# Third layer-norm/Wx chunk taken out of the shared AUX schedule and run in the tail on its own banks, with the first of the two remaining chunks given new slots

A Trainium2 kernel in raw Bass, reviewed for correctness before it was run.

## The reference

~~~python
import numpy as np
import jax
import jax.numpy as jnp
def _softmax(x, axis=-1):
    return jax.nn.softmax(x, axis=axis)
def _gelu(x):
    return jax.nn.gelu(x, approximate=True)
def _silu(x):
    return jax.nn.silu(x)
def _sigmoid(x):
    return jax.nn.sigmoid(x)
def _layernorm(x, axis=-1, eps=1e-05):
    m = jnp.mean(x, axis=axis, keepdims=True)
    v = jnp.var(x, axis=axis, keepdims=True)
    return (x - m) / jnp.sqrt(v + eps)
def _scatter_add(tgt, idx, src, axis=0):
    return tgt.at[idx].add(src)
def _segment_sum(src, seg, n):
    return jax.ops.segment_sum(src, seg, n)
kernel_name = 'mk_conv_attn_hybrid_d2_conv_nchw128_r2_171883'
def setup_inputs(seed: int=0):
    np.random.seed(seed)
    _w = jnp.asarray
    def _rec_inputs():
        import jax
        import jax.numpy as jnp
        _gk = jax.random.key(seed)
        x = -0.0005207 + 1.001 * jax.random.normal(jax.random.fold_in(_gk, 1), (4, 64, 32, 32), jnp.float32)
        return x
    x = _rec_inputs()
    def _L0_conv_setup():
        import jax, jax.numpy as jnp
        import numpy as np
        B, C, H, W = (4, 64, 32, 32)
        MEDIA_C = 32
        key = jax.random.key(seed)
        ks = jax.random.split(key, 5)
        return {'x': jax.random.normal(ks[0], (B, C, H, W), dtype=jnp.float32), 'wq': jax.random.normal(ks[1], (MEDIA_C, C), dtype=jnp.float32) * (1.0 / np.sqrt(C)), 'wk': jax.random.normal(ks[2], (MEDIA_C, C), dtype=jnp.float32) * (1.0 / np.sqrt(C)), 'wv': jax.random.normal(ks[3], (MEDIA_C, C), dtype=jnp.float32) * (1.0 / np.sqrt(C)), 'wo': jax.random.normal(ks[4], (C, MEDIA_C), dtype=jnp.float32) * (1.0 / np.sqrt(MEDIA_C))}
    _L0_conv_all = _L0_conv_setup()
    _L0_conv_in = {k: v for k, v in _L0_conv_all.items() if k in ('wq', 'wk', 'wv', 'wo')}
    del _L0_conv_all
    def _L1_attn_setup():
        import jax, jax.numpy as jnp
        import numpy as np
        NEG_INF = -1e+30
        key = jax.random.key(seed)
        ks = jax.random.split(key, 5)
        B, N, D, H = (4, 1024, 64, 8)
        scale = 0.02
        return {'x': jax.random.normal(ks[0], (B, N, D), dtype=jnp.float32), 'Wq': jax.random.normal(ks[1], (D, D * H), dtype=jnp.float32) * scale, 'Wk': jax.random.normal(ks[2], (D, D * H), dtype=jnp.float32) * scale, 'Wv': jax.random.normal(ks[3], (D, D * H), dtype=jnp.float32) * scale, 'Wo': jax.random.normal(ks[4], (D * H, D), dtype=jnp.float32) * scale}
    _L1_attn_all = _L1_attn_setup()
    _L1_attn_in = {k: v for k, v in _L1_attn_all.items() if k in ('Wq', 'Wk', 'Wv', 'Wo')}
    del _L1_attn_all
    def _L1_ffn_setup():
        import jax, jax.numpy as jnp
        import numpy as np
        BN_EPS = 1e-05
        key = jax.random.key(seed)
        k1, k2, k3 = jax.random.split(key, 3)
        B, T, I, H = (32, 1024, 64, 64)
        x = jax.random.normal(k1, (B, T, I), dtype=jnp.float32)
        W = jax.random.normal(k2, (H, I), dtype=jnp.float32) * (1.0 / np.sqrt(I))
        V = jnp.linalg.qr(jax.random.normal(k3, (H, H), dtype=jnp.float32))[0]
        gamma = jnp.ones((H,), dtype=jnp.float32)
        beta = jnp.zeros((H,), dtype=jnp.float32)
        return {'x': x, 'W': W, 'V': V, 'gamma': gamma, 'beta': beta}
    _L1_ffn_all = _L1_ffn_setup()
    _L1_ffn_in = {k: v for k, v in _L1_ffn_all.items() if k in ('W', 'V', 'gamma', 'beta')}
    del _L1_ffn_all
    return {'x': x, 'L0_conv_wq': _L0_conv_in['wq'], 'L0_conv_wk': _L0_conv_in['wk'], 'L0_conv_wv': _L0_conv_in['wv'], 'L0_conv_wo': _L0_conv_in['wo'], 'L1_attn_Wq': _L1_attn_in['Wq'], 'L1_attn_Wk': _L1_attn_in['Wk'], 'L1_attn_Wv': _L1_attn_in['Wv'], 'L1_attn_Wo': _L1_attn_in['Wo'], 'L1_ffn_W': _L1_ffn_in['W'], 'L1_ffn_V': _L1_ffn_in['V'], 'L1_ffn_gamma': _L1_ffn_in['gamma'], 'L1_ffn_beta': _L1_ffn_in['beta']}
def reference(x, L0_conv_wq, L0_conv_wk, L0_conv_wv, L0_conv_wo, L1_attn_Wq, L1_attn_Wk, L1_attn_Wv, L1_attn_Wo, L1_ffn_W, L1_ffn_V, L1_ffn_gamma, L1_ffn_beta):
    import jax
    import jax.numpy as jnp
    def _L0_conv_ref(x, wq, wk, wv, wo):
        import jax, jax.numpy as jnp
        import numpy as np
        B, C, H, W = (4, 64, 32, 32)
        MEDIA_C = 32
        b, c, h, w = x.shape
        n = h * w
        xf = x.reshape(b, c, n)
        q = jnp.einsum('mc,bcn->bmn', wq, xf)
        k = jnp.einsum('mc,bcn->bmn', wk, xf)
        v = jnp.einsum('mc,bcn->bmn', wv, xf)
        att = jnp.einsum('bmi,bmj->bij', k, q)
        att = jax.nn.softmax(att, axis=2)
        agg = jnp.einsum('bij,bmj->bmi', att, v)
        out = x + jnp.einsum('cm,bmn->bcn', wo, agg).reshape(b, c, h, w)
        return out
    def _L1_attn_ref(x, Wq, Wk, Wv, Wo):
        import jax, jax.numpy as jnp
        import numpy as np
        NEG_INF = -1e+30
        B, N, D = x.shape
        H = Wq.shape[1] // D
        q = (x @ Wq).reshape(B, N, H, D).transpose(0, 2, 1, 3)
        k = (x @ Wk).reshape(B, N, H, D).transpose(0, 2, 1, 3)
        v = (x @ Wv).reshape(B, N, H, D).transpose(0, 2, 1, 3)
        scores = jnp.einsum('bhqd,bhkd->bhqk', q, k) / D ** 0.5
        causal = jnp.triu(jnp.ones((N, N), dtype=bool), k=1)
        scores = jnp.where(causal[None, None], NEG_INF, scores)
        attn = jax.nn.softmax(scores, axis=-1)
        out = jnp.einsum('bhqk,bhkd->bhqd', attn, v)
        out = out.transpose(0, 2, 1, 3).reshape(B, N, H * D)
        return out @ Wo
    def _L1_ffn_ref(x, W, V, gamma, beta):
        import jax, jax.numpy as jnp
        import numpy as np
        BN_EPS = 1e-05
        B, T, H = (x.shape[0], x.shape[1], W.shape[0])
        Wx = jnp.einsum('bti,hi->bth', x, W)
        flat = Wx.reshape(B * T, H)
        mean = jnp.mean(flat, axis=0)
        var = jnp.var(flat, axis=0)
        Wx = ((flat - mean) * jax.lax.rsqrt(var + BN_EPS) * gamma + beta).reshape(B, T, H)
        Vt = V.T
        def step(yt, wx_t):
            yt = jax.nn.sigmoid(wx_t + yt @ Vt)
            return (yt, yt)
        y0 = jnp.zeros((B, H), dtype=Wx.dtype)
        _, ys = jax.lax.scan(step, y0, jnp.swapaxes(Wx, 0, 1))
        return jnp.swapaxes(ys, 0, 1)
    def _gn(v, G=32, eps=1e-05):
        B_, C_, H_, W_ = v.shape
        g = v.reshape(B_, G, C_ // G, H_, W_)
        m = jnp.mean(g, axis=(2, 3, 4), keepdims=True)
        s = jnp.var(g, axis=(2, 3, 4), keepdims=True)
        return ((g - m) / jnp.sqrt(s + eps)).reshape(v.shape)
    def _ln_c(v, eps=1e-06):
        m = jnp.mean(v, axis=1, keepdims=True)
        s = jnp.var(v, axis=1, keepdims=True)
        return (v - m) / jnp.sqrt(s + eps)
    def _ln_t(v, eps=1e-05):
        m = jnp.mean(v, axis=-1, keepdims=True)
        s = jnp.var(v, axis=-1, keepdims=True)
        return (v - m) / jnp.sqrt(s + eps)
    def _to_tokens(v):
        B_, C_, H_, W_ = v.shape
        return v.reshape(B_, C_, H_ * W_).transpose(0, 2, 1)
    def _from_tokens(t, like):
        B_, C_, H_, W_ = like.shape
        return t.transpose(0, 2, 1).reshape(B_, C_, H_, W_)
    x = _L0_conv_ref(x, L0_conv_wq, L0_conv_wk, L0_conv_wv, L0_conv_wo)
    t = _to_tokens(x)
    t = t + _L1_attn_ref(_ln_t(t), L1_attn_Wq, L1_attn_Wk, L1_attn_Wv, L1_attn_Wo)
    t = t + _L1_ffn_ref(_ln_t(t), L1_ffn_W, L1_ffn_V, L1_ffn_gamma, L1_ffn_beta)
    x = _from_tokens(t, x)
    return x
_drawn_inputs = setup_inputs
def setup_inputs(seed=0):
    import zlib
    import numpy as np
    out = dict(_drawn_inputs(seed))
    spreads = {'L1_ffn_gamma': (1.0, 0.6), 'L1_ffn_beta': (0.0, 0.569)}
    factors = {'L1_attn_Wq': 8.0, 'L1_attn_Wk': 8.0, 'L1_attn_Wv': 8.0, 'L1_attn_Wo': 8.0}
    for name, (base, spread) in spreads.items():
        noise = np.random.default_rng([zlib.crc32(name.encode()), seed]).standard_normal(out[name].shape)
        drawn = base * np.exp(spread * noise) if base else spread * noise
        out[name] = jnp.asarray(drawn.astype(out[name].dtype))
    for name, factor in factors.items():
        out[name] = (out[name] * factor).astype(out[name].dtype)
    return out
~~~

## The kernel before

This version passed the check below.

Parts that the change does not touch are left out, as marked.

~~~python
import concourse.bass as bass
from concourse import mybir
from contextlib import ExitStack
B, C, N = 4, 64, 1024
MC = 32
H, D = 8, 64
P = 128
NT = N // P
CW = 512
NC = N // CW
TPC = CW // P
HEADS = B * H
PO = C + 1
CONV_ITEMS, ATTN_ITEMS = NT * NC, 9
PAIRS = H // 2
UNITS = B + B * PAIRS
ITEMS = B * CONV_ITEMS + B * H * ATTN_ITEMS
HALVES = B * NC + B * H * NC
ST_RING, MX_RING, P_RING, E_RING, Q_RING, S_RING = 3, 2, 10, 10, 3, 4
LAG = 6
CONV_WHOLE, ATTN_WHOLE = 4, 6
LN_EPS = 1e-5
HALF_SWEEPS = 5
FULL_SWEEPS = 5
RESIDUAL_LIMIT = 2.0 ** -19
K_IDENT, K_AVG, K_MASK_T, K_MASK_R = 0, 128, 256, 384
CONST_COLS = 512
NEG = -1e30
ATTN_RUNS = [
# ... lines 30 to 39 left out
SPLIT_ITEM = 2
ATTN_ITEM_OF_HALF = (2, 8)
ATTN_MAXES = [
# ... lines 43 to 50 left out
    ([(7, 4, 4, 0)], 4, 29, 1),
]
ATTN_MAX_COLS = 32
CONV_PREP = list(range(-12, 4))
ATTN_PREP = [-22 + 2 * (k // 2) for k in range(2 * ATTN_ITEMS)]
ATTN_PREP_1 = [-21 + 2 * (k // 2) for k in range(2 * ATTN_ITEMS)]
PROJECTIONS = ((False, 0), (True, 0), (True, 1), (False, 1))
PROJECT_SLOTS = (-19, -17, -15, -10)
CONV_MAXT_SLOTS, CONV_VALUES_SLOT, CONV_VALUES_SLOT_0 = (-4, 4), -2, 2
QUERY_SLOTS, QUERY_SLOTS_1 = (-30, -26), (-25, -23)
ATTN_MAXT_SLOT, ATTN_VALUES_SLOTS = -4, (-2, 2)
FIRST_SLOT = -12
LN1_GROUPS = ((0, 1), (1, 2), (2, B))
LN1_SLOT, LN1_PACE = (22, 66, 96), (0, 1, 2)
LN1_STEP_SLOTS = ((24, 25, 26), (75, 77, 79), (129, 131, 133))
LN1_APPLY_SLOT = (27, 81, 148, 220)
KEY_SLOTS = ((32, 34), (90, 94), (154, 158), (226, 230))
MATRIX_SLOTS = (8, 10, 24, 26)
LN3_SLOT = (143, 215, 287)
LN3_PAIR_SLOT = 233
LN3_THIRD_SLOT = 305
LN3_TRANSPOSE_SLOTS, WX_SLOTS = (248, 256, 350), (252, 262, 352)
LAST_STATS_SLOT = 346
def first_slot(v):
    return CONV_ITEMS * v if v < B else CONV_ITEMS * B + 2 * ATTN_ITEMS * (v - B)
def unit_of(i):
    return i // CONV_ITEMS if i < CONV_ITEMS * B else B + (i - CONV_ITEMS * B) // (2 * ATTN_ITEMS)
def batch_of(v):
    return v if v < B else (v - B) // PAIRS
def runs_of(i):
    n = i - first_slot(unit_of(i))
    return [(n % NT, n // NT * TPC, TPC, 0)] if unit_of(i) < B else ATTN_RUNS[n // 2]
def value_runs(i):
    v = unit_of(i)
    n = (i - first_slot(v)) // 2
    if v < B or n not in (SPLIT_ITEM, SPLIT_ITEM + 1):
        return [(i, run) for run in runs_of(i)]
    if n == SPLIT_ITEM:
        return [(i, runs_of(i)[0])]
    return [(i - 2, runs_of(i - 2)[1])] + [(i, run) for run in runs_of(i)]
def last_turn(i):
    v = unit_of(i)
    return i + 2 if v >= B and (i - first_slot(v)) // 2 == SPLIT_ITEM else i
# ... lines 94 to 101 left out
CLOSED_BY = [(v, c, 0, first_slot(v) + NT * (c + 1) - 1) for v in range(B) for c in range(NC)] \
# ... lines 103 to 109 left out
PREPS = sorted((g, v, k) for v in range(UNITS) for k, g in enumerate(prep_slots(v)))
AUXES = sorted(
# ... lines 112 to 122 left out
    + [(g, 3, "keys", 2 * b + c) for b in range(B) for c, g in enumerate(KEY_SLOTS[b])]
    + [(g, 4, "ln3_transpose", k) for k, g in enumerate(LN3_TRANSPOSE_SLOTS)]
    + [(g, 4, "wx", k) for k, g in enumerate(WX_SLOTS)]
)
def preps_at(g):
# ... lines 128 to 144 left out
def build(nc, x_cm, x_tm, conv_w, conv_vo, attn_w, ffn, gb, const, out):
    f32, f16, bf16, i32 = mybir.dt.float32, mybir.dt.float16, mybir.dt.bfloat16, mybir.dt.int32
    ALU, ACT, AX = mybir.AluOpType, mybir.ActivationFunctionType, mybir.AxisListType.X
    SCALE = float(D) ** -0.5
    ctx = ExitStack()
    with ctx:
        def sb(name, shape, dt=f32):
            return ctx.enter_context(nc.sbuf_tensor(name, shape, dt))
        def sem(name):
            return ctx.enter_context(nc.semaphore(name))
# ... lines 155 to 164 left out
        wo = aw[:, 3]
        ffn_w = sb("ffn_weights", [P, 2, P])
        gbt = sb("gamma_beta", [P, 2])
        cst = sb("constants", [P, CONST_COLS])
# ... lines 169 to 207 left out
        xh = sb("ln_out", [P, NT, 2, C])
        xh3 = sb("ln3_tokens", [P, NT * B * C])
        xh3T = sb("ln3_channels", [P, 2 * N])
        t2T = sb("tokens_channels", [P, 2 * CW])
        wx = xc[:, 2 * N:4 * N]
        wx_raw = xc[:, 0:2 * N]
        wx16 = sb("wx_fp16", [P, 2 * N], f16)
        v16 = sb("v_fp16", [P, P], f16)
# ... lines 216 to 219 left out
        zsw = x16[:].bitcast(f32).rearrange("p (k c) -> p k c", k=4)
        bst = sb("bn_stats", [P, 8, 6])
        bmv = sb("bn_mean_var", [P, 2])
        bwk = sb("bn_scratch", [P, 8])
# ... lines 224 to 228 left out
        diff = x16[:].bitcast(f32)
        outt = xh3T
        banks = [ctx.enter_context(nc.psum_tensor(f"bank{i}", [P, CW], f32)) for i in range(8)]
        ST, MX, OT, AUX = banks[0:3], banks[3:5], banks[5:7], banks[7]
        LN_BANKS, WX_BANKS, BN_BANK = (MX[0], OT[1]), (ST[2], AUX), OT[0]
        V_BANKS = [MX[0], MX[1], OT[1], OT[0]]
        T2_BANKS = [ST[0], ST[1], OT[1], MX[1]]
        FLAG_BANK, SEQ_BANK = MX[0], MX[1]
        HW = CW // 2
# ... lines 238 to 264 left out
        s_rstd1 = sem("ln_rstd_ready")
        s_values = sem("values_accumulated")
        s_recip = sem("reciprocal")
        s_scaled = sem("outputs_scaled")
        s_added = sem("outputs_added")
        s_chain = sem("dve_chain")
        s_pool_chain = sem("pool_chain")
        s_xt = sem("ln_out_ready")
        s_xs = sem("attn_keys_split_dma")
        s_rstd3 = sem("ln3_rstd_ready")
        s_l3 = sem("ln3_ready")
        s_l3t = sem("ln3_third_batch_ready")
        s_tr = sem("ln3_transposes_in_psum")
        s_trc = sem("ln3_transposes_copied")
        s_t2 = sem("token_transposes_in_psum")
        s_t2c = sem("token_transposes_copied")
        s_wxp = sem("wx_in_psum")
        s_bn1 = sem("bn_means_local")
        s_bn2 = sem("bn_averages_in_psum")
        s_bn3 = sem("bn_averages_read")
        s_bn5 = sem("bn_affine_ready")
        s_wx = sem("wx_ready")
        s_wx16 = sem("wx16_ready")
        s_v = sem("sweep_products")
        s_z = sem("sweep_pre_activations")
        s_y = sem("sweep_chunks")
        s_df = sem("last_step_chunks")
        s_dm = sem("last_step_max_ready")
        s_dmt = sem("last_step_max_transposed")
        s_flag = sem("flag_ready")
        s_sv = sem("sequential_products")
        s_sz = sem("sequential_pre_activations")
        s_sy = sem("sequential_steps")
        s_out = sem("out_added")
        s_store = sem("out_stored")
        block = ctx.enter_context(nc.Block())
        CHAIN = [0]
        OPENED = set()
        LAST_SLOT = ITEMS + LAG
        FIRST_BANKS = ST[0], ST[1], ST[2], OT[1]
        def chunk(y, k):
            return y[:, k // 2, 1 + (k % 2) * CW:1 + (k % 2 + 1) * CW]
        def of_heads(t, r):
# ... lines 308 to 316 left out
        def wx_parts(k):
            if k < 3:
                return [(slice(k * CW, (k + 1) * CW), wx_raw[:, k * CW:(k + 1) * CW])]
            return [(slice(k * CW + h * HW, k * CW + (h + 1) * HW), WX_BANKS[h][:, 0:HW]) for h in range(2)]
        def pe_split_product(o, stationary, moving):
            nc.tensor.matmul(o, stationary[0], moving[0], start=True, stop=False)
            return nc.tensor.matmul(o, stationary[1], moving[1], start=False, stop=True)
        def pe_conv_prep(m):
            _, v, k = PREPS[m]
            if m >= MX_RING:
                nc.tensor.wait_ge(s_prep_used, m - MX_RING + 1)
            o, q = MX[m % MX_RING], q_hi[v % Q_RING]
            t, part = k // NC, k % NC
            if (t, part) in ((0, 0), (0, 1), (TPC, 0)):
# ... lines 331 to 335 left out
            nc.tensor.matmul(o[:], q[:, t * P:(t + 1) * P], cxs[:, v * N + part * CW:v * N + (part + 1) * CW],
                             start=True, stop=True).then_inc(s_prep, 1)
        def pe_max_masks(m):
            _, v, k = PREPS[m]
            nc.tensor.wait_ge(s_prep_used, m + 2 - MX_RING)
            for r in range(2):
                opened = False
                for t, j0, tiles, at in ATTN_MAXES[k // 2][0]:
                    if j0 + tiles - 1 == t:
                        end = (at + tiles) * P
                        nc.tensor.matmul(MX[(m + r) % MX_RING][:, end - P:end], identbf[:], masks[:, 1, :],
                                         start=not opened, stop=False, skip_group_check=True)
                        opened = True
        def pe_maxes(m):
            _, v, k = PREPS[m]
# ... lines 351 to 356 left out
            for t, j0, tiles, at in runs:
                for r in range(2):
                    last[r] = nc.tensor.matmul(MX[(m + r) % MX_RING][:, at * P:(at + tiles) * P],
                                               q[rows(r), t * P:(t + 1) * P],
                                               xs_hi[rows(r), b * N + j0 * P:b * N + (j0 + tiles) * P],
                                               start=not masked, stop=True, skip_group_check=True)
            for r in range(2):
                last[r].then_inc(s_prep, 1)
        def pe_conv_scores(i):
# ... lines 366 to 370 left out
            j, t0, tiles, _ = runs_of(i)[0]
            nc.tensor.matmul(ST[i % ST_RING][:], cxs[:, v * N + j * P:v * N + (j + 1) * P],
                             q_hi[v % Q_RING][:, t0 * P:(t0 + tiles) * P],
                             start=True, stop=True).then_inc(s_scores, 1)
        def pe_score_masks(i):
            nc.tensor.wait_ge(s_probs, i + 2 - ST_RING)
            for r in range(2):
                opened = False
                for j, t0, tiles, at in runs_of(i):
                    if j == t0:
                        nc.tensor.matmul(ST[(i + r) % ST_RING][:, at * P:(at + 1) * P], identbf[:],
                                         masks[:, 0, :], start=not opened, stop=False, skip_group_check=True)
                        opened = True
# ... lines 384 to 401 left out
        def pe_values(i):
# ... lines 403 to 411 left out
            for item, (j, t0, tiles, at) in value_runs(i):
                for k in range(tiles):
# ... lines 414 to 421 left out
                    if whole(item):
                        ins = nc.tensor.matmul(dst, e32[:, item % E_RING, cols], v32[v % 2][:, j, r, :],
                                               start=opens, stop=True, skip_group_check=True)
                        continue
                    hi, lo = p_hi[:, item % P_RING, cols], p_lo[:, item % P_RING, cols]
                    nc.tensor.matmul(dst, hi, v_hi[v % 2][:, j, r, :], start=opens, stop=False,
                                     skip_group_check=True)
                    nc.tensor.matmul(dst[:, 0:C], hi, v_lo[v % 2][:, j, r, :], start=False, stop=False,
                                     skip_group_check=True)
                    ins = nc.tensor.matmul(dst, lo, v_hi[v % 2][:, j, r, :], start=False, stop=True,
                                           skip_group_check=True)
            ins.then_inc(s_values, 1)
        def pe_transpose(dst, source, k, t):
            g = ((k % 2) * TPC + t) * B * C + (k // 2) * P
            return nc.tensor.transpose(dst[:, t * P:(t + 1) * P], source[:, g:g + P], cst[:, K_IDENT:K_IDENT + P])
        def pe_transposes(dst, source, k):
            for t in range(TPC):
                ins = pe_transpose(dst, source, k, t)
# ... lines 440 to 445 left out
        def pe_aux(m):
# ... lines 447 to 449 left out
            if what == "conv_matrix":
                nc.tensor.wait_ge(s_cvo, 16)
                ins = nc.tensor.matmul(AUX[:, 0:C], cvo[:, 0:P], cvo[:, P:P + C], start=True, stop=True)
            elif what == "max_transpose_half":
                nc.tensor.wait_ge(s_rowmax, k + 1)
# ... lines 455 to 483 left out
            elif what == "matrix":
                if k == 0:
                    nc.tensor.wait_ge(s_w, 16)
                    nc.tensor.wait_ge(s_wt, 3)
                r = C * (k % 2)
                for pair in range(H // 2):
                    if k < 2:
                        ins = nc.tensor.matmul(AUX[:, pair * C:(pair + 1) * C], wqT[r:r + C, pair, :],
                                               wkT[r:r + C, pair, 0:C], start=True, stop=True)
                    else:
                        ins = nc.tensor.matmul(AUX[:, pair * C:(pair + 1) * C], wvT[r:r + C, pair, :],
                                               wo[r:r + C, pair, :], start=True, stop=True)
            elif what == "keys":
                if k % 2 == 0:
                    nc.tensor.wait_ge(s_xt, k // 2 + 1)
                for t in range(TPC):
                    ins = nc.tensor.transpose(AUX[:, t * P:(t + 1) * P],
                                              xh[:, k % 2 * TPC + t, :, :].rearrange("p a c -> p (a c)"),
                                              cst[:, K_IDENT:K_IDENT + P])
            elif what == "ln3_transpose":
                nc.tensor.wait_ge(s_l3, k + 1)
                if k == 2:
                    nc.tensor.wait_ge(s_l3t, 1)
                ins = pe_transposes(AUX, xh3, k)
            elif what == "wx":
                if k == 0:
                    nc.tensor.wait_ge(s_ffn, 32)
                ins = nc.tensor.matmul(AUX[:], ffn_w[:, 0, :], xh3T[:, k * CW:(k + 1) * CW], start=True, stop=True)
            ins.then_inc(s_aux, 1)
        @block.tensor
        def _(pe):
            pe.wait_ge(s_cws, 1)
            for k in range(4):
                if k % 2 == 0:
                    pe.wait_ge(s_x16, k // 2 + 1)
                pe_project(FIRST_BANKS[k], k).then_inc(s_first, 1)
            pe_aux(0)
            for g in range(FIRST_SLOT, LAST_SLOT):
                if g == CONV_MAXT_SLOTS[0]:
                    pe.wait_ge(s_cst, 16)
                if g == LAG:
                    pe.wait_ge(s_init, 2)
                for i in TURNS_AT.get(g, ()):
                    pe_values(i)
                for m in auxes_at(g):
                    pe_aux(m)
                preps, items = preps_at(g), items_at(g)
                pairs = [ms[0] for ms in preps if len(ms) == 2]
                singles = [ms[0] for ms in preps if len(ms) == 1]
                for m in singles[:1]:
                    pe_conv_prep(m)
                if len(items) == 1:
                    pe_conv_scores(g)
                for m in singles[1:]:
                    pe_conv_prep(m)
                for m in pairs:
                    pe_max_masks(m)
                if len(items) == 2:
                    pe_score_masks(g)
                for m in pairs:
                    pe_maxes(m)
                if len(items) == 2:
                    pe_scores(g)
            pe.wait_ge(s_l3t, 2)
            for t in range(TPC):
                pe.wait_ge(s_l3, 4 + t)
                ins = pe_transpose(LN_BANKS[t // 2], xh3, 3, t)
                if t % 2:
                    ins.then_inc(s_tr, 1)
            pe.wait_ge(s_aux_used, len(AUXES))
            for h in range(2):
                pe.wait_ge(s_trc, h + 1)
                nc.tensor.matmul(WX_BANKS[h][:, 0:HW], ffn_w[:, 0, :], xh3T[:, 3 * CW + h * HW:3 * CW + (h + 1) * HW],
                                 start=True, stop=True).then_inc(s_wxp, 1)
            for k in (3, 2):
                pe_transposes(T2_BANKS[k], tok, k).then_inc(s_t2, 1)
            pe.wait_ge(s_bn1, 1)
            nc.tensor.matmul(BN_BANK[:, 0:2], cst[:, K_AVG:K_AVG + P], bmv[:], start=True, stop=True) \
                .then_inc(s_bn2, 1)
            for k in range(2):
                pe_transposes(T2_BANKS[k], tok, k).then_inc(s_t2, 1)
            pe.wait_ge(s_bn3, 1)
            pe.wait_ge(s_t2c, 2)
            for w in range(HALF_SWEEPS):
                for k in range(4):
                    if w == 0:
                        pe.wait_ge(s_wx16, k + 1)
                    pe.wait_ge(s_y, 4 * w + k + 1)
                    yp = y16[w % 2][:, k // 2, (k % 2) * CW:(k % 2) * CW + CW]
                    nc.tensor.matmul(V_BANKS[k][:], ident16[:], wx16[:, k * CW:(k + 1) * CW], start=True, stop=False)
                    nc.tensor.matmul(V_BANKS[k][:], v16[:], yp, start=False, stop=True).then_inc(s_v, 1)
            for w in range(FULL_SWEEPS):
                for k in range(4):
                    pe.wait_ge(s_y, 4 * (HALF_SWEEPS + w) + k + 1)
                    yp = y32[w % 2][:, k // 2, (k % 2) * CW:(k % 2) * CW + CW]
                    nc.tensor.matmul(V_BANKS[k][:], ffn_w[:, 1, :], yp, start=True, stop=True).then_inc(s_v, 1)
            pe.wait_ge(s_dm, 1)
            nc.tensor.transpose(FLAG_BANK[0:1, 0:P], dmax[:, 4:5], cst[:, K_IDENT:K_IDENT + P]).then_inc(s_dmt, 1)
            pe.wait_ge(s_flag, 1)
            f = pe.value_load(flag[0:1, 0:1], min_val=0, max_val=1)
            yl = y32[FULL_SWEEPS % 2]
            with pe.If(f > 0):
                with pe.Fori(0, N) as t:
                    pe.wait_ge(s_sy, t + 1)
                    nc.tensor.matmul(SEQ_BANK[:, 0:2], ffn_w[:, 1, :],
                                     yl[:, :, bass.ds(t, 1)].rearrange("p a b -> p (a b)"),
                                     start=True, stop=True).then_inc(s_sv, 1)
        def act_item(i):
            nc.scalar.wait_ge(s_scores, i + 1)
            if i >= E_RING and whole(i - E_RING):
                nc.scalar.wait_ge(s_values, last_turn(i - E_RING) + 1)
            elif i >= E_RING:
                nc.scalar.wait_ge(s_rest, rests(i - E_RING))
            o, scale = ST[i % ST_RING], 1.0 if unit_of(i) < B else SCALE
            ins = nc.scalar.activation(e32[:, i % E_RING, :], o[:], ACT.Exp, scale=scale)
            if not whole(i):
# ... lines 600 to 603 left out
        def act_project(o, k):
            v, (is_key, c) = k // 4, PROJECTIONS[k % 4]
            if is_key:
                return nc.scalar.activation(cxs[:, v * N + c * CW:v * N + (c + 1) * CW], o[:], ACT.Identity,
                                            bias=one[:])
            return nc.scalar.activation(q_hi[v % Q_RING][:, c * CW:(c + 1) * CW], o[:], ACT.Copy)
        def act_aux(m):
            _, _, what, k = AUXES[m]
# ... lines 612 to 614 left out
            if what == "conv_matrix":
                nc.scalar.activation(wov_hi[:], AUX[:, 0:C], ACT.Copy).then_inc(s_aux_cast, 1)
            elif what == "project":
                act_project(AUX, k).then_inc(s_aux_cast, 1)
            elif what == "conv_values":
                if k >= 2:
                    nc.scalar.wait_ge(s_values, first_slot(k - 1))
                x = AUX[:].rearrange("p (t c) -> p t c", c=C)
                nc.scalar.activation(v32[k % 2][:, :, 0, 0:C], x, ACT.Copy)
                nc.scalar.activation(v_hi[k % 2][:, :, 0, 0:C], x, ACT.Copy).then_inc(s_aux_cast, 1)
            elif what == "values":
                v, c = k // 2, k % 2
                nc.scalar.wait_ge(s_values, first_slot(v - 1))
                x, tiles = AUX[:].rearrange("p (t r c) -> p t r c", r=2, c=C), slice(c * TPC, (c + 1) * TPC)
                nc.scalar.activation(v32[v % 2][:, tiles, :, 0:C], x, ACT.Copy)
                nc.scalar.activation(v_hi[v % 2][:, tiles, :, 0:C], x, ACT.Copy).then_inc(s_aux_cast, 1)
            elif what == "queries":
                nc.scalar.activation(q_hi[k // 2 % Q_RING][:, k % 2 * CW:(k % 2 + 1) * CW], AUX[:],
                                     ACT.Copy).then_inc(s_aux_cast, 1)
            elif what == "matrix":
                nc.scalar.activation(of_heads(a_hi if k < 2 else pr_hi, k % 2), aux_by_pair(),
                                     ACT.Copy).then_inc(s_aux_cast, 1)
            elif what == "keys":
                nc.scalar.activation(xs_hi[:, k * CW:(k + 1) * CW], AUX[:], ACT.Copy).then_inc(s_aux_cast, 1)
            elif what == "ln3_transpose":
                nc.scalar.activation(xh3T[:, k * CW:(k + 1) * CW], AUX[:], ACT.Copy).then_inc(s_aux_used, 1)
            else:
                nc.scalar.activation(wx_raw[:, k * CW:(k + 1) * CW], AUX[:], ACT.Copy).then_inc(s_aux_used, 1)
        @block.scalar
        def _(act):
            act.dma_start(xc[C:P, 0:CW], x_cm[0][:, 0:CW]).then_inc(s_x[0], 16)
            act.dma_start(xc[C:P, CW:N], x_cm[0][:, CW:N]).then_inc(s_x_later, 16)
            act.dma_start(cst[:], const).then_inc(s_cst, 16)
            act.dma_start(aw[:].rearrange("p w g c -> p (w g c)"), attn_w).then_inc(s_w, 16)
            act.wait_ge(s_one, 1)
            nc.scalar.activation(act_table[:], one[:], ACT.Exp)
            for k in range(4):
                act.wait_ge(s_first, k + 1)
                act_project(FIRST_BANKS[k], k).then_inc(s_first_cast, 1)
            act_aux(0)
            for g in range(FIRST_SLOT, LAST_SLOT):
                for m in auxes_at(g):
                    act_aux(m)
                for i in items_at(g):
                    act_item(i)
            nc.scalar.activation(act_table[:], cst[:, 0:1], ACT.Sigmoid)
            for h in range(2):
                act.wait_ge(s_tr, h + 1)
                nc.scalar.activation(xh3T[:, 3 * CW + h * HW:3 * CW + (h + 1) * HW], LN_BANKS[h][:, (2 * h) * P:(2 * h + 2) * P],
                                     ACT.Copy).then_inc(s_trc, 1)
            for k in (3, 2):
                act.wait_ge(s_t2, 4 - k)
                nc.scalar.activation(t2T[:, (k - 2) * CW:(k - 1) * CW], T2_BANKS[k][:], ACT.Copy).then_inc(s_t2c, 1)
            act.wait_ge(s_bn5, 1)
            for k in range(4):
                for cols, src in wx_parts(k):
                    ins = nc.scalar.activation(y16[0][:, k // 2, 1 + cols.start - k // 2 * N:1 + cols.stop - k // 2 * N],
                                               src, ACT.Sigmoid, scale=bwk[:, 5:6], bias=bwk[:, 6:7])
                ins.then_inc(s_y, 1)
            for w in range(HALF_SWEEPS):
                dst = y16[(w + 1) % 2] if w < HALF_SWEEPS - 1 else y32[0]
                for k in range(4):
                    act.wait_ge(s_v, 4 * w + k + 1)
                    if w >= 1:
                        act.wait_ge(s_v, min(4 * w + k + 1, 4 * (w - 1) + k + 2))
                    nc.scalar.activation(dst[:, k // 2, 1 + (k % 2) * CW:1 + (k % 2) * CW + CW],
                                         V_BANKS[k][:], ACT.Sigmoid).then_inc(s_y, 1)
            for w in range(FULL_SWEEPS):
                dst = y32[(w + 1) % 2]
                for k in range(4):
                    act.wait_ge(s_z, 4 * w + k + 1)
                    nc.scalar.activation(dst[:, k // 2, 1 + (k % 2) * CW:1 + (k % 2) * CW + CW],
                                         zsw[:, k, :], ACT.Sigmoid).then_inc(s_y, 1)
            act.wait_ge(s_flag, 1)
            f = act.value_load(flag[0:1, 0:1], min_val=0, max_val=1)
            yl = y32[FULL_SWEEPS % 2]
            with act.If(f > 0):
                with act.Fori(0, N) as t:
                    act.wait_ge(s_sz, t + 1)
                    nc.scalar.activation(yl[:, :, bass.ds(t + 1, 1)].rearrange("p a b -> p (a b)"), zseq[:],
                                         ACT.Sigmoid).then_inc(s_sy, 1)
        def dve_prep(m):
            _, v, k = PREPS[m]
            o = MX[m % MX_RING]
            nc.vector.wait_ge(s_prep, m + 1)
            if v < B:
# ... lines 701 to 826 left out
        def dve_norms(g):
# ... lines 828 to 848 left out
            if g == LAST_STATS_SLOT + 5:
                x, y, mean, scale = ln3_views_of_half(0, B - 1, B)
                link(nc.vector.tensor_tensor(out=y, in0=x, in1=mean, op=ALU.subtract))
                nc.vector.tensor_tensor(out=y, in0=y, in1=scale, op=ALU.mult).then_inc(s_l3, 1)
        def last_stats(c):
            for t in range(c * TPC, (c + 1) * TPC):
                ins = nc.vector.bn_stats(stats3[:, t, :], tok[:, (t * B + B - 1) * C:(t + 1) * B * C])
            link(ins)
            for t in range(c * TPC, (c + 1) * TPC):
# ... lines 858 to 860 left out
        def _(dve):
            link(nc.vector.memset(one[:], 0.0))
            nc.vector.memset(one[0:1, :], 1.0).then_inc(s_one, 1)
            dve.wait_ge(s_cw, 16)
            link(nc.vector.tensor_copy(cw_hi[:], cw[:]))
            nc.vector.tensor_tensor(out=cw_lo[:], in0=cw[:], in1=cw_hi[:], op=ALU.subtract).then_inc(s_cws, 1)
            for h, loaded in enumerate((s_x[0], s_x_later)):
                cols = slice(h * CW, (h + 1) * CW)
                dve.wait_ge(loaded, 32)
                link(nc.vector.tensor_copy(x16[:, cols], xc[:, cols]))
                nc.vector.tensor_tensor(out=x16[C:P, cols], in0=xc[C:P, cols], in1=x16[C:P, cols],
# ... lines 872 to 880 left out
            for g in range(FIRST_SLOT, LAST_SLOT):
# ... lines 882 to 896 left out
                            dve_rowmax_half(v, c)
                for v in range(B, UNITS):
                    if g == prep_slots(v)[-1]:
                        dve_rowmax(v)
                for m in auxes_at(g):
                    dve_aux(m)
                dve_norms(g)
            dve.wait_ge(s_added, HALVES - 1)
            dve.wait_ge(s_scaled, HALVES)
            dst = tok3[:, TPC:NT, (B - 1) * C:B * C]
            link(nc.vector.tensor_tensor(out=dst, in0=scaled[:, (HALVES - 1) % S_RING, :, :], in1=dst, op=ALU.add))
            last_stats(1)
            for step in range(4):
                ln3_rstd(step, B - 1, B, TPC, NT)
            for t in range(TPC, NT):
                n = t * B + B - 1
                nc.vector.tensor_scalar(xh3[:, n * C:(n + 1) * C], tok[:, n * C:(n + 1) * C], mv[:, n, 0:1],
                                        rstd[:, n:n + 1], ALU.subtract, ALU.mult).then_inc(s_l3, 1)
            for i in range(2):
                nc.vector.memset(y32[i][:, :, 0:1], 0.0)
            nc.vector.tensor_copy(v16[:], ffn_w[:, 1, :])
            dve.wait_ge(s_wxp, 1)
            nc.vector.bn_stats(bst[:, 6, :], WX_BANKS[0][:, 0:HW])
            dve.wait_ge(s_wxp, 2)
            link(nc.vector.bn_stats(bst[:, 7, :], WX_BANKS[1][:, 0:HW]))
            nc.vector.bn_aggr(bmv[:], bst[:].rearrange("p k c -> p (k c)")).then_inc(s_bn1, 1)
            dve.wait_ge(s_bn1, 1)
            dve.wait_ge(s_bn2, 1)
            avg = BN_BANK
            nc.vector.tensor_copy(bwk[:, 0:1], avg[:, 0:1])
            nc.vector.tensor_tensor(out=bwk[:, 1:2], in0=bmv[:, 0:1], in1=avg[:, 0:1], op=ALU.subtract)
            nc.vector.tensor_scalar_add(bwk[:, 2:3], avg[:, 1:2], 1e-5).then_inc(s_bn3, 1)
            dve.wait_ge(s_bn3, 1)
            link(nc.vector.scalar_tensor_tensor(out=bwk[:, 3:4], in0=bwk[:, 1:2], scalar=bwk[:, 1:2], in1=bwk[:, 2:3],
                                                op0=ALU.mult, op1=ALU.add))
            r, t = bwk[:, 4:5], bwk[:, 7:8]
            nc.vector.tensor_scalar(bwk[:, 2:3], bwk[:, 3:4], -0.5, None, ALU.mult)
            dve_rsqrt_start(r, bwk[:, 3:4])
            for _ in range(3):
                link(nc.vector.scalar_tensor_tensor(out=t, in0=r, scalar=r, in1=bwk[:, 2:3],
                                                    op0=ALU.mult, op1=ALU.mult))
                link(nc.vector.scalar_tensor_tensor(out=r, in0=t, scalar=1.5, in1=r, op0=ALU.add, op1=ALU.mult))
            link(nc.vector.tensor_tensor(out=bwk[:, 5:6], in0=bwk[:, 4:5], in1=gbt[:, 0:1], op=ALU.mult))
            link(nc.vector.tensor_tensor(out=bwk[:, 7:8], in0=bwk[:, 5:6], in1=bwk[:, 0:1], op=ALU.mult))
            nc.vector.tensor_tensor(out=bwk[:, 6:7], in0=gbt[:, 1:2], in1=bwk[:, 7:8],
                                    op=ALU.subtract).then_inc(s_bn5, 1)
            dve.wait_ge(s_bn5, 1)
            for dst, done in ((wx16, s_wx16), (wx, s_wx)):
                for k in range(4):
                    if k == 3 and dst is wx16:
                        dve.wait_ge(s_y, 4)
                    for cols, src in wx_parts(k):
                        ins = nc.vector.tensor_scalar(dst[:, cols], src, bwk[:, 5:6], bwk[:, 6:7], ALU.mult, ALU.add)
                    ins.then_inc(done, 1)
            ya, yb = y32[(FULL_SWEEPS - 1) % 2], y32[FULL_SWEEPS % 2]
            ALL = 4 * (HALF_SWEEPS + FULL_SWEEPS)
# ... lines 953 to 955 left out
            def step_max(k):
                dve.wait_ge(s_df, k + 1)
                return nc.vector.tensor_reduce(out=dmax[:, k:k + 1], in_=diff[:, k * CW:(k + 1) * CW], axis=AX,
                                               op=ALU.max, apply_absolute_value=True)
            dve.wait_ge(s_wx, 4)
            dve.wait_ge(s_t2, 4)
            dve.wait_ge(s_t2c, 2)
            for w in range(FULL_SWEEPS):
                for k in range(4):
                    dve.wait_ge(s_v, 4 * (HALF_SWEEPS + w) + k + 1)
                    if w:
                        dve.wait_ge(s_y, 4 * (HALF_SWEEPS + w) + k + 1)
                    nc.vector.tensor_tensor(out=zsw[:, k, :], in0=V_BANKS[k][:], in1=wx[:, k * CW:(k + 1) * CW],
                                            op=ALU.add).then_inc(s_z, 1)
                    if w == FULL_SWEEPS - 1 and k == 2:
                        dve.wait_ge(s_y, ALL + 1)
                        out_add(0)
            step_max(0)
            for k in range(1, 4):
                dve.wait_ge(s_y, ALL + k + 1)
                out_add(k)
                ins = step_max(k)
            link(ins)
            nc.vector.reduce_max(dmax[:, 4:5], dmax[:, 0:4], AX).then_inc(s_dm, 1)
            dve.wait_ge(s_dmt, 1)
            link(nc.vector.reduce_max(dmax[0:1, 5:6], FLAG_BANK[0:1, 0:P], AX))
            nc.vector.tensor_scalar(flag[0:1, 0:1], dmax[0:1, 5:6], RESIDUAL_LIMIT, None, ALU.is_gt).then_inc(s_flag, 1)
            dve.wait_ge(s_flag, 1)
            f = dve.value_load(flag[0:1, 0:1], min_val=0, max_val=1)
            with dve.If(f > 0):
                nc.vector.memset(diff[:, 0:1], 0.0).then_inc(s_sy, 1)
                wx2 = wx[:].rearrange("p (a n) -> p a n", a=2)
                with dve.Fori(0, N) as t:
                    dve.wait_ge(s_sv, t + 1)
                    nc.vector.tensor_tensor(out=zseq[:], in0=SEQ_BANK[:, 0:2],
                                            in1=wx2[:, :, bass.ds(t, 1)].rearrange("p a b -> p (a b)"),
                                            op=ALU.add).then_inc(s_sz, 1)
                dve.wait_ge(s_sy, N + 1)
                dve.wait_ge(s_store, 4 * 16)
                for k in range(4):
                    out_add(k)
# ... lines 997 to 1015 left out
        POOL_STEPS = [0]
# ... lines 1017 to 1083 left out
        def _(sp):
# ... lines 1085 to 1091 left out
            sp.dma_start(tok[:], x_tm).then_inc(s_tok, 16)
            sp.dma_start(ffn_w[:], ffn).then_inc(s_ffn, 16)
            sp.dma_start(gbt[:], gb).then_inc(s_ffn, 16)
            for m, (_, _, what, k) in enumerate(AUXES):
# ... lines 1096 to 1123 left out
AUX_OF = {(what, k): m for m, (_, _, what, k) in enumerate(AUXES)}
SPLIT_AUXES = ("project", "conv_matrix", "conv_values", "values", "queries", "matrix", "keys")
AUX_CASTS_BY = [sum(what in SPLIT_AUXES for _, _, what, _ in AUXES[:m + 1])
                for m in range(len(AUXES))]
TURNS_AT, HALVES_AT = {}, {}
# ... lines 1129 to 1136 left out
def kernel(x, L0_conv_wq, L0_conv_wk, L0_conv_wv, L0_conv_wo, L1_attn_Wq, L1_attn_Wk, L1_attn_Wv, L1_attn_Wo,
# ... lines 1138 to 1146 left out
    for i, w in enumerate((L0_conv_wq, L0_conv_wk)):
        for part in range(1, 4):
            conv_w[:, i, part * MC:(part + 1) * MC] = np.tile(np.asarray(w).T, (2, 1))
# ... lines 1150 to 1156 left out
    gb = np.stack([np.tile(np.asarray(L1_ffn_gamma), 2), np.tile(np.asarray(L1_ffn_beta), 2)], axis=1)
# ... lines 1158 to 1167 left out
    aps = {k: nc.dram_tensor(f"in_{k}", v.shape, mybir.dt.from_np(v.dtype), kind="ExternalInput").ap()
           for k, v in arrays.items()}
    out = nc.dram_tensor("out", (B * C, N), mybir.dt.float32, kind="ExternalOutput").ap()
# ... lines 1171 to 1174 left out
~~~

## The change

The third chunk of the FFN layer norm is only ready near the last slot, so its transpose and its Wx product held up the in-order AUX schedule at slots 350 and 352. The change runs them after the slot loop instead. They go through `MX[1]` and `ST[0]`, with `s_tr`, `s_trc` and `s_wxp` each counting one step more and a new semaphore `s_wxc` for the copied chunk. DVE takes the chunk's batch-norm statistics from `wx_raw` in the tail, and the first two chunks stay in the AUX schedule, the first at adjusted slots.

~~~diff
--- before.py
+++ after.py
@@ -68,9 +68,9 @@
 MATRIX_SLOTS = (8, 10, 24, 26)
 LN3_SLOT = (143, 215, 287)
 LN3_PAIR_SLOT = 233
 LN3_THIRD_SLOT = 305
-LN3_TRANSPOSE_SLOTS, WX_SLOTS = (248, 256, 350), (252, 262, 352)
+LN3_TRANSPOSE_SLOTS, WX_SLOTS = (250, 256), (254, 262)
 LAST_STATS_SLOT = 346
 def first_slot(v):
     return CONV_ITEMS * v if v < B else CONV_ITEMS * B + 2 * ATTN_ITEMS * (v - B)
 def unit_of(i):
@@ -282,8 +282,9 @@
         s_bn1 = sem("bn_means_local")
         s_bn2 = sem("bn_averages_in_psum")
         s_bn3 = sem("bn_averages_read")
         s_bn5 = sem("bn_affine_ready")
+        s_wxc = sem("wx_third_chunk_copied")
         s_wx = sem("wx_ready")
         s_wx16 = sem("wx16_ready")
         s_v = sem("sweep_products")
         s_z = sem("sweep_pre_activations")
@@ -501,10 +502,8 @@
                                               xh[:, k % 2 * TPC + t, :, :].rearrange("p a c -> p (a c)"),
                                               cst[:, K_IDENT:K_IDENT + P])
             elif what == "ln3_transpose":
                 nc.tensor.wait_ge(s_l3, k + 1)
-                if k == 2:
-                    nc.tensor.wait_ge(s_l3t, 1)
                 ins = pe_transposes(AUX, xh3, k)
             elif what == "wx":
                 if k == 0:
                     nc.tensor.wait_ge(s_ffn, 32)
@@ -544,23 +543,28 @@
                     pe_maxes(m)
                 if len(items) == 2:
                     pe_scores(g)
             pe.wait_ge(s_l3t, 2)
+            pe.wait_ge(s_l3, 3)
+            pe_transposes(MX[1], xh3, 2).then_inc(s_tr, 1)
+            pe.wait_ge(s_trc, 1)
+            nc.tensor.matmul(ST[0][:], ffn_w[:, 0, :], xh3T[:, 2 * CW:3 * CW], start=True, stop=True).then_inc(s_wxp, 1)
             for t in range(TPC):
                 pe.wait_ge(s_l3, 4 + t)
                 ins = pe_transpose(LN_BANKS[t // 2], xh3, 3, t)
                 if t % 2:
                     ins.then_inc(s_tr, 1)
             pe.wait_ge(s_aux_used, len(AUXES))
             for h in range(2):
-                pe.wait_ge(s_trc, h + 1)
+                pe.wait_ge(s_trc, h + 2)
                 nc.tensor.matmul(WX_BANKS[h][:, 0:HW], ffn_w[:, 0, :], xh3T[:, 3 * CW + h * HW:3 * CW + (h + 1) * HW],
                                  start=True, stop=True).then_inc(s_wxp, 1)
             for k in (3, 2):
                 pe_transposes(T2_BANKS[k], tok, k).then_inc(s_t2, 1)
             pe.wait_ge(s_bn1, 1)
             nc.tensor.matmul(BN_BANK[:, 0:2], cst[:, K_AVG:K_AVG + P], bmv[:], start=True, stop=True) \
                 .then_inc(s_bn2, 1)
+            pe.wait_ge(s_wxc, 1)
             for k in range(2):
                 pe_transposes(T2_BANKS[k], tok, k).then_inc(s_t2, 1)
             pe.wait_ge(s_bn3, 1)
             pe.wait_ge(s_t2c, 2)
@@ -657,10 +661,14 @@
                     act_aux(m)
                 for i in items_at(g):
                     act_item(i)
             nc.scalar.activation(act_table[:], cst[:, 0:1], ACT.Sigmoid)
+            act.wait_ge(s_tr, 1)
+            nc.scalar.activation(xh3T[:, 2 * CW:3 * CW], MX[1][:], ACT.Copy).then_inc(s_trc, 1)
+            act.wait_ge(s_wxp, 1)
+            nc.scalar.activation(wx_raw[:, 2 * CW:3 * CW], ST[0][:], ACT.Copy).then_inc(s_wxc, 1)
             for h in range(2):
-                act.wait_ge(s_tr, h + 1)
+                act.wait_ge(s_tr, h + 2)
                 nc.scalar.activation(xh3T[:, 3 * CW + h * HW:3 * CW + (h + 1) * HW], LN_BANKS[h][:, (2 * h) * P:(2 * h + 2) * P],
                                      ACT.Copy).then_inc(s_trc, 1)
             for k in (3, 2):
                 act.wait_ge(s_t2, 4 - k)
@@ -914,11 +922,14 @@
                                         rstd[:, n:n + 1], ALU.subtract, ALU.mult).then_inc(s_l3, 1)
             for i in range(2):
                 nc.vector.memset(y32[i][:, :, 0:1], 0.0)
             nc.vector.tensor_copy(v16[:], ffn_w[:, 1, :])
-            dve.wait_ge(s_wxp, 1)
+            dve.wait_ge(s_wxc, 1)
+            for h in (4, 5):
+                nc.vector.bn_stats(bst[:, h, :], wx_raw[:, h * HW:(h + 1) * HW])
+            dve.wait_ge(s_wxp, 2)
             nc.vector.bn_stats(bst[:, 6, :], WX_BANKS[0][:, 0:HW])
-            dve.wait_ge(s_wxp, 2)
+            dve.wait_ge(s_wxp, 3)
             link(nc.vector.bn_stats(bst[:, 7, :], WX_BANKS[1][:, 0:HW]))
             nc.vector.bn_aggr(bmv[:], bst[:].rearrange("p k c -> p (k c)")).then_inc(s_bn1, 1)
             dve.wait_ge(s_bn1, 1)
             dve.wait_ge(s_bn2, 1)
~~~

## The check

The check is the build for the chip, then a run in the instruction-level simulator with its race detector on. The run must end, and the outputs must be finite and agree with the reference within bounds. The ways it can end:

A. it passes
B. a data race: two accesses to the same memory (SBUF, PSUM or DRAM) that nothing orders, a PSUM bank conflict among them
C. a semaphore race: a wait that different increments can meet, or an increment or clear that is not ordered with a wait and can change what the wait sees
D. deadlock or hang: instructions wait on each other for ever, whether the build finds the cycle, the simulator stops, or the run times out
E. NaN or inf turns up in an output or on the way
F. wrong values: finite, but they differ from the reference by more than the check allows
G. a read of memory that was never written or still holds another tile's data, or an access out of bounds
H. the build refuses the kernel: no space, an operand or instruction that the hardware rules do not allow, or a check of the builder such as low-precision accumulation
I. the chip stops the program with an error

## The review, before the run

**Tail, bank by bank**

- `MX[1]`: its earlier readers are the DVE preps, the last at slot 328. PE writes it after `pe.wait_ge(s_l3, 3)`, which DVE raises at slot 351. ACT reads it and raises `s_trc` to 1. PE rewrites it as `T2_BANKS[3]` only after waiting for `s_trc` 3. Safe.
- `ST[0]`: its last item is 351 (351 % 3 = 0). ACT reads that item before the copy that raises `s_trc`, and PE waits for `s_trc` 1 before the Wx product. The next writer is `T2_BANKS[0]`, behind `pe.wait_ge(s_wxc, 1)`. Safe.
- `LN_BANKS` and `WX_BANKS`: order unchanged, thresholds moved up by one.

**Tail counts**

- `s_tr`: PE raises it three times. ACT waits for 1, then 2 and 3.
- `s_trc`: ACT raises it three times. PE waits for 1, then 2 and 3.
- `s_wxp`: PE raises it three times. ACT waits for 1, DVE for 2 and 3.
- DVE raises `s_l3` to 7 before it waits for `s_wxc`, so the tail has no cycle.
- `bst` rows 4 and 5 are written before `bn_aggr`. The later ACT read of `wx_raw` chunk 2 follows `s_bn5`, which follows `s_wxc`.

Shapes, dtypes and numerics are as before.

**AUX slots (least trusted)**

`LN3_TRANSPOSE_SLOTS, WX_SLOTS = (250, 256), (254, 262)` moves two entries. Attention unit `v` starts at 64 + 18(v − 4).

- Unit 16 starts at 280. `QUERY_SLOTS = (-30, -26)` puts its two query products at 250 and 254, exactly the new slots.
- Unit 14 (244) has values at 242 and 246. Unit 15 (262) has its max transpose at 258 and values at 260 and 264.
- The old 248, 252, 256 and 262 were all free.

`ATTN_PREP` for unit 15 covers the even slots 240 to 256, so slots 250 and 254 both hold a prep pair.

The engines at slot 250:

1. PE runs every entry of `auxes_at(g)` before `pe_max_masks`/`pe_maxes`. There is one AUX bank, so the second entry must wait until the first is released through `s_aux_used`.
2. For "queries", ACT raises only `s_aux_cast`; "queries" is in `SPLIT_AUXES`. Since GpSimd cannot touch PSUM (the Trainium skill, "PSUM — Partial Sum Buffer"), the low part and the `s_aux_used` increment fall to DVE in `dve_aux`.
3. DVE calls `dve_aux` at the end of its slot, after `dve_rowmax(v)`. The row max at `prep_slots(v)[-1]` needs that slot's prep, so `dve_prep` comes earlier still. It begins with `nc.vector.wait_ge(s_prep, m + 1)`.

If "queries" sorts first, PE waits at `ln3_transpose` for DVE to release the query tile. DVE waits in `dve_prep` for the maxes that PE issues only after `ln3_transpose`. ACT can finish the cast but cannot raise `s_aux_used` for it. This is a closed cycle, and slot 254 repeats it with `wx`.

The sort key decides the order: "ln3_transpose" and "wx" carry 4 and "keys" carries 3. The key for "queries" is in omitted lines and is probably lower. If it were more than 4, `ln3_transpose` would run first, ACT alone would release it, and there would be no cycle. The other doubt is whether unit 16 uses `QUERY_SLOTS` or `QUERY_SLOTS_1`. The latter fits unit 4, whose ordinary slots 34 and 38 meet a key transpose and a projection.

The other placements that can be computed put one AUX entry in each slot that has preps, which suggests the schedule relies on it.

**Smaller doubts**

An omitted line could still name `("wx", 2)` or `("ln3_transpose", 2)` and fail at build. The omitted `dve_aux` code presumably takes statistics for chunks 0 and 1 unchanged.

A 30%, B 4%, C 2%, D 56%, E 1%, F 3%, G 2%, H 2%, I 0%

Forecast: D

## The result

The version deadlocked.

~~~text
DeadlockException: Deadlock detected!
simulate(): machine quiescent with 16 timeline(s) still parked — deadlock:
  core 0 I-11046: parked on SemWait { wait: SyncWait { sync_type: semaphore, id: 120, ant_name: Some("prep_in_psum"), wait_mode: sem_ge_imm, wait_value: Some(273), wait_reg: None }, receive_overhead_ns: 7 }
  core 0 I-11048: parked on DeviceAcquire { device: Engine { engine: DVE, component: WAIT_STAGE }, role: OTHER, parts: DeviceParts { mask: 65535, mode: 0 } }
  core 0 I-11050: parked on DeviceAcquire { device: Engine { engine: DVE, component: WAIT_STAGE }, role: OTHER, parts: DeviceParts { mask: 65535, mode: 0 } }
  core 0 I-11052: parked on DeviceAcquire { device: Engine { engine: DVE, component: WAIT_STAGE }, role: OTHER, parts: DeviceParts { mask: 65535, mode: 0 } }
  core 0 I-11054: parked on DeviceAcquire { device: Engine { engine: DVE, component: WAIT_STAGE }, role: OTHER, parts: DeviceParts { mask: 65535, mode: 0 } }
  core 0 I-11056: parked on DeviceAcquire { device: Engine { engine: DVE, component: WAIT_STAGE }, role: OTHER, parts: DeviceParts { mask: 65535, mode: 0 } }
  core 0 I-11058: parked on DeviceAcquire { device: Engine { engine: DVE, component: WAIT_STAGE }, role: OTHER, parts: DeviceParts { mask: 65535, mode: 0 } }
  core 0 I-12317: parked on SemWait { wait: SyncWait { sync_type: semaphore, id: 128, ant_name: Some("probs_written"), wait_mode: sem_ge_imm, wait_value: Some(251), wait_reg: None }, receive_overhead_ns: 35 }
  core 0 I-12319: parked on DeviceAcquire { device: Engine { engine: Pool, component: WAIT_STAGE }, role: OTHER, parts: DeviceParts { mask: 65535, mode: 0 } }
  core 0 I-12321: parked on DeviceAcquire { device: Engine { engine: Pool, component: WAIT_STAGE }, role: OTHER, parts: DeviceParts { mask: 65535, mode: 0 } }
  core 0 I-12323: parked on DeviceAcquire { device: Engine { engine: Pool, component: WAIT_STAGE }, role: OTHER, parts: DeviceParts { mask: 65535, mode: 0 } }
  core 0 I-12325: parked on DeviceAcquire { device: Engine { engine: Pool, component: WAIT_STAGE }, role: OTHER, parts: DeviceParts { mask: 65535, mode: 0 } }
  core 0 I-12648: parked on SemWait { wait: SyncWait { sync_type: semaphore, id: 124, ant_name: Some("aux_used"), wait_mode: sem_ge_imm, wait_value: Some(100), wait_reg: None }, receive_overhead_ns: 0 }
  core 0 I-5350: parked on SemWait { wait: SyncWait { sync_type: semaphore, id: 124, ant_name: Some("aux_used"), wait_mode: sem_ge_imm, wait_value: Some(95), wait_reg: None }, receive_overhead_ns: 12 }
[cut]
~~~

## The repair

A later version passed the same check. Against the failing version:

~~~diff
--- before.py
+++ after.py
@@ -46,35 +46,35 @@
     ([(4, 0, 4, 0)], 4, 8, 1),
     ([(4, 4, 1, 0), (6, 4, 3, 1)], 1, 11, 1),
     ([(5, 0, 4, 0)], 4, 25, 1),
     ([(6, 0, 4, 0)], 4, 15, 1),
     ([(7, 0, 4, 0)], 4, 28, 1),
     ([(7, 4, 4, 0)], 4, 29, 1),
 ]
 ATTN_MAX_COLS = 32
 CONV_PREP = list(range(-12, 4))
-ATTN_PREP = [-22 + 2 * (k // 2) for k in range(2 * ATTN_ITEMS)]
-ATTN_PREP_1 = [-21 + 2 * (k // 2) for k in range(2 * ATTN_ITEMS)]
+ATTN_PREP = [-24 + 2 * (k // 2) for k in range(2 * ATTN_ITEMS)]
+ATTN_PREP_1 = [-23 + 2 * (k // 2) for k in range(2 * ATTN_ITEMS)]
 PROJECTIONS = ((False, 0), (True, 0), (True, 1), (False, 1))
 PROJECT_SLOTS = (-19, -17, -15, -10)
 CONV_MAXT_SLOTS, CONV_VALUES_SLOT, CONV_VALUES_SLOT_0 = (-4, 4), -2, 2
-QUERY_SLOTS, QUERY_SLOTS_1 = (-30, -26), (-25, -23)
+QUERY_SLOTS, QUERY_SLOTS_1 = (-32, -28), (-27, -25)
 ATTN_MAXT_SLOT, ATTN_VALUES_SLOTS = -4, (-2, 2)
 FIRST_SLOT = -12
 LN1_GROUPS = ((0, 1), (1, 2), (2, B))
 LN1_SLOT, LN1_PACE = (22, 66, 96), (0, 1, 2)
 LN1_STEP_SLOTS = ((24, 25, 26), (75, 77, 79), (129, 131, 133))
 LN1_APPLY_SLOT = (27, 81, 148, 220)
-KEY_SLOTS = ((32, 34), (90, 94), (154, 158), (226, 230))
+KEY_SLOTS = ((32, 34), (88, 92), (154, 160), (226, 232))
 MATRIX_SLOTS = (8, 10, 24, 26)
-LN3_SLOT = (143, 215, 287)
-LN3_PAIR_SLOT = 233
-LN3_THIRD_SLOT = 305
+LN3_SLOT = (147, 219, 291)
+LN3_PAIR_SLOT = 237
+LN3_THIRD_SLOT = 309
 LN3_TRANSPOSE_SLOTS, WX_SLOTS = (250, 256), (254, 262)
 LAST_STATS_SLOT = 346
 def first_slot(v):
     return CONV_ITEMS * v if v < B else CONV_ITEMS * B + 2 * ATTN_ITEMS * (v - B)
 def unit_of(i):
     return i // CONV_ITEMS if i < CONV_ITEMS * B else B + (i - CONV_ITEMS * B) // (2 * ATTN_ITEMS)
 def batch_of(v):
     return v if v < B else (v - B) // PAIRS
 def runs_of(i):
~~~

## Which parts matter

Each of these was run through the same check:

- only the part of the repair at lines 55 to 56 (from `ATTN_PREP = [-22 + 2 * (k // 2) for k in range(2 * ATTN_ITEMS)]`) of the failing version: deadlocked, as before
- only the part of the repair at lines 60 to 60 (from `QUERY_SLOTS, QUERY_SLOTS_1 = (-30, -26), (-25, -23)`) of the failing version: deadlocked, as before
- only the part of the repair at lines 67 to 71 (from `KEY_SLOTS = ((32, 34), (90, 94), (154, 158), (226, 230))`) of the failing version: deadlocked, as before
- the repair without its part at lines 55 to 56 (from `ATTN_PREP = [-22 + 2 * (k // 2) for k in range(2 * ATTN_ITEMS)]`) of the failing version: passed the check
- the repair without its part at lines 60 to 60 (from `QUERY_SLOTS, QUERY_SLOTS_1 = (-30, -26), (-25, -23)`) of the failing version: deadlocked, as before
- the repair without its part at lines 67 to 71 (from `KEY_SLOTS = ((32, 34), (90, 94), (154, 158), (226, 230))`) of the failing version: deadlocked, as before

## Why

The fault is `LN3_TRANSPOSE_SLOTS, WX_SLOTS = (250, 256), (254, 262)` beside `QUERY_SLOTS, QUERY_SLOTS_1 = (-30, -26), (-25, -23)`. Attention units start every 18 slots from 64, and unit 16 starts at 280. Its two query products therefore sit at slots 250 and 254, the same slots as the moved transpose and Wx product.

**The message in numbers**

- DVE waits for `prep_in_psum` to reach 273, which is `nc.vector.wait_ge(s_prep, m + 1)` with m = 272. The conv units take 64 preps and units 4 to 14 take 11 × 18 = 198. Index 272 is thus unit 15, k = 10, at slot 262 − 22 + 10 = 250.
- A count of the AUX entries due before slot 250 gives 94. It is 25 for the conv part, 4 matrices, 8 keys, 24 queries, 22 value halves and 11 max transposes. The query product is then entry 94 and the transpose entry 95. The wait for `aux_used` to reach 95 fits PE waiting at entry 95 for entry 94's release. The list is partly left out, so this is a reconstruction, but it meets the printed number exactly.

**The cycle, in code order within slot 250**

1. PE issues the query product, then meets `ln3_transpose`, which needs the single AUX bank back. `pe_max_masks` and `pe_maxes` come later in PE's slot.
2. DVE runs `dve_prep` and waits for the result of those maxes. `dve_aux`, which by elimination releases the query tile, comes later in DVE's slot.
3. ACT's "queries" branch raises only `s_aux_cast`, so ACT cannot make that release.

PE waits for DVE's later release, and DVE waits for PE's later maxes. Pool's wait for `probs_written` 251 belongs to item 250, whose scores PE has not issued, so Pool is only held up.

**The repair**

With offsets taken from 64 modulo 18:

| Entries | Offsets |
|---|---|
| Old queries | 6, 10 |
| New queries | 4, 8 |
| Slots 250 and 254 | 6, 10 |
| Old keys at 90, 158, 230 | 8, 4, 4 |
| New keys at 88, 92, 160, 232 | 6, 10, 6, 6 |

- Moving the queries alone clears 250 and 254. It puts queries of units 7, 11 and 15 on the old key slots 90, 158 and 230. That run deadlocked.
- Moving lines 67 to 71 alone leaves 250 and 254 shared, and also sets keys on old query slots such as 88 and 92. That run deadlocked, as did the repair without its query part.
- The query and key moves together leave one AUX entry in each of these slots, and the repair without `ATTN_PREP` passed. The `ATTN_PREP` lines are therefore not needed, and alone they deadlocked.

This cures the cycle, because PE no longer has to wait for a same-slot DVE release before it issues that slot's maxes.

The runs do not separate `KEY_SLOTS` from `LN3_SLOT`, `LN3_PAIR_SLOT` and `LN3_THIRD_SLOT`. The arithmetic needs only `KEY_SLOTS`; queries and keys alone are not run. Returning the first pair to 248 and 252, both free under the old query slots, would be smaller still; not run.

The repair leaves the new tail code as it was, and it passed. The tail, `s_wxc` and the shifted thresholds have no part in the fault.

## On a chip

A chip would hang too: the waits close a cycle between two in-order instruction streams, so no timing frees them. This rests on the code and on the Trainium skill, "Debugging Trainium Hangs", which lists an unsatisfiable set of semaphore waits as a cause of kernel hangs and describes the execute timeout that a hang runs into; it was not run on a chip.

## The review in hindsight

The review was right. The deciding step placed unit 16's queries from its first slot: "at 250 and 254, exactly the new slots". It then followed program order on both engines: PE runs every AUX entry before the maxes, and DVE runs `dve_prep` before `dve_aux`. It also saw that ACT's "queries" branch raises only `s_aux_cast`, which leaves the release to DVE.

Its two open doubts, the sort key of "queries" and which query slots unit 16 uses, hung on lines left out above. The message, read with the reconstructed count, settles both: `prep_in_psum` 273 counts out to slot 250, and `aux_used` 95 fits a query product at index 94 followed by the transpose at 95. In the other order ACT would have released entry 94.

The claim that slot 254 repeats the cycle is sound by the same reading, but the run stopped at 250 and does not show it.

## What to carry to other kernels

When a static schedule shares one bank among several kinds of job, any move of one job's slot needs a check against every other job's slots, computed per unit; a period, here 18, makes that a short table of remainders. Two jobs in one slot deadlock when the first is released by an engine that, earlier in the same slot, waits for work the issuing engine does after the second. Moving one job out of a collision can drop it onto a third, as the query-only run fits, so the whole table should be checked again after the fix.
